# Packing the edge list as two 16-bit halves, an exact bf16 form of the first-row search, and a later schedule for the second windows

A Trainium2 kernel in Tile, reviewed for correctness before it was run.

## The reference

~~~python
import numpy as np
import jax
import jax.numpy as jnp
def _softmax(x, axis=-1):
    return jax.nn.softmax(x, axis=axis)
def _gelu(x):
    return jax.nn.gelu(x, approximate=True)
def _silu(x):
    return jax.nn.silu(x)
def _sigmoid(x):
    return jax.nn.sigmoid(x)
def _layernorm(x, axis=-1, eps=1e-05):
    m = jnp.mean(x, axis=axis, keepdims=True)
    v = jnp.var(x, axis=axis, keepdims=True)
    return (x - m) / jnp.sqrt(v + eps)
def _scatter_add(tgt, idx, src, axis=0):
    return tgt.at[idx].add(src)
def _segment_sum(src, seg, n):
    return jax.ops.segment_sum(src, seg, n)
kernel_name = 'mk_gnn_preln_d1_gnn_r8_1a4c0d'
def setup_inputs(seed: int=0):
    np.random.seed(seed)
    _w = jnp.asarray
    def _rec_inputs():
        import jax
        import jax.numpy as jnp
        _gk = jax.random.key(seed)
        x = -0.0005121 + 1.001 * jax.random.normal(jax.random.fold_in(_gk, 1), (6250, 64), jnp.float32)
        _s = jax.random.randint(jax.random.fold_in(_gk, 2), (100000,), 0, 6250, jnp.int32)
        _d = jax.random.randint(jax.random.fold_in(_gk, 3), (100000,), 0, 6250, jnp.int32)
        _loop = jnp.arange(6250, dtype=jnp.int32)
        src = jnp.concatenate([_s, _d, _loop])
        dst = jnp.concatenate([_d, _s, _loop])
        _o = jnp.argsort(dst, stable=True)
        src = src[_o]
        dst = dst[_o]
        edge_attr_64 = -8.16379e-05 + 0.999858 * jax.random.normal(jax.random.fold_in(_gk, 12), (206250, 64), jnp.float32)
        return (x, src, dst, edge_attr_64)
    x, src, dst, edge_attr_64 = _rec_inputs()
    def _L0_gnn_setup():
        import jax, jax.numpy as jnp
        import numpy as np
        N_NODES = 6250
        N_EDGES = 200000
        HID = 64
        key = jax.random.key(seed)
        ks = jax.random.split(key, 8)
        node_feat = jax.random.normal(ks[0], (N_NODES, HID), dtype=jnp.float32)
        edge_feat = jax.random.normal(ks[1], (N_EDGES, HID), dtype=jnp.float32)
        src = jax.random.randint(ks[2], (N_EDGES,), 0, N_NODES, dtype=jnp.int32)
        dst = jax.random.randint(ks[3], (N_EDGES,), 0, N_NODES, dtype=jnp.int32)
        s1 = 1.0 / np.sqrt(HID)
        s2 = 1.0 / np.sqrt(2 * HID)
        W1 = jax.random.uniform(ks[4], (HID, 2 * HID), jnp.float32, -s1, s1)
        b1 = jax.random.uniform(ks[5], (2 * HID,), jnp.float32, -s1, s1)
        W2 = jax.random.uniform(ks[6], (2 * HID, HID), jnp.float32, -s2, s2)
        b2 = jax.random.uniform(ks[7], (HID,), jnp.float32, -s2, s2)
        return {'node_feat': node_feat, 'edge_feat': edge_feat, 'src': src, 'dst': dst, 'W1': W1, 'b1': b1, 'W2': W2, 'b2': b2}
    _L0_gnn_all = _L0_gnn_setup()
    _L0_gnn_in = {k: v for k, v in _L0_gnn_all.items() if k in ('W1', 'b1', 'W2', 'b2')}
    del _L0_gnn_all
    return {'x': x, 'src': src, 'dst': dst, 'edge_attr_64': edge_attr_64, 'L0_gnn_W1': _L0_gnn_in['W1'], 'L0_gnn_b1': _L0_gnn_in['b1'], 'L0_gnn_W2': _L0_gnn_in['W2'], 'L0_gnn_b2': _L0_gnn_in['b2']}
def reference(x, src, dst, edge_attr_64, L0_gnn_W1, L0_gnn_b1, L0_gnn_W2, L0_gnn_b2):
    import jax
    import jax.numpy as jnp
    def _L0_gnn_ref(node_feat, edge_feat, src, dst, W1, b1, W2, b2):
        import jax, jax.numpy as jnp
        import numpy as np
        N_NODES = 6250
        N_EDGES = 200000
        HID = 64
        msg = node_feat[src] + edge_feat
        agg = jax.ops.segment_sum(msg, dst, num_segments=node_feat.shape[0])
        h = jax.nn.relu(agg @ W1 + b1)
        return h @ W2 + b2
    h = jnp.maximum(_layernorm(x, axis=-1), 0.0)
    x = x + _L0_gnn_ref(h, edge_attr_64, src, dst, L0_gnn_W1, L0_gnn_b1, L0_gnn_W2, L0_gnn_b2)
    return x
_drawn_inputs = setup_inputs
def setup_inputs(seed=0):
    import zlib
    import numpy as np
    out = dict(_drawn_inputs(seed))
    spreads = {}
    factors = {'L0_gnn_b1': 7.07, 'L0_gnn_b2': 3.761}
    for name, (base, spread) in spreads.items():
        noise = np.random.default_rng([zlib.crc32(name.encode()), seed]).standard_normal(out[name].shape)
        drawn = base * np.exp(spread * noise) if base else spread * noise
        out[name] = jnp.asarray(drawn.astype(out[name].dtype))
    for name, factor in factors.items():
        out[name] = (out[name] * factor).astype(out[name].dtype)
    return out
~~~

## The kernel before

This version passed the check below.

Parts that the change does not touch are left out, as marked.

~~~python
import struct
from contextlib import ExitStack
import concourse.bass as bass
import concourse.tile as tile
from concourse import mybir
from concourse.bass import ds
from concourse.masks import make_identity
from concourse._compat import with_exitstack
F32 = mybir.dt.float32
BF16 = mybir.dt.bfloat16
I32 = mybir.dt.int32
I16 = mybir.dt.int16
U8 = mybir.dt.uint8
F8 = mybir.dt.float8e5
F32R = mybir.dt.float32r
AF = mybir.ActivationFunctionType
OP = mybir.AluOpType
AX = mybir.AxisListType
PSUM = bass.MemoryType.PSUM
P = 128
N = 6250
E = 206250
D = 64
HID = 128
EPS = 1e-5
NP = 126
J = 8
G = -(-E // (P * J))
GN = 256
GB = 2
W = 42
CN = 42
JQ = 4
JP = 3
CT = JQ * JP
CE = CT * P
CQ = JP * P
QS = (0, 9, 20, 24)
WQ = 18
QP = 32
assert WQ <= QP and JQ * QP == 128 and QS[-1] + WQ == CN
WR = 64
WR_BITS = 6
ACOLS = N + W + WR
GP = 17
GA = G - GP
EA = GA * P * J
JL = 4
assert (E - (G - 1) * P * J) <= P * JL and J % JL == 0
HI = 49
LO_BITS = 7
DST_BITS = 13
V = 3
SLOTS = 127
NX = 14
BT = 84
BN = V * BT
NW = 23
SB = 3
ST = 6
STEPS = BT // ST
FRESH = 8
SC = ST * V
TURNS = (13, 8, 3)
UNPACK = (23, 22, 9, 8)
TURN = ((0, "k"), (1, "0"), (2, "1"), (2, "v"), (3, "p"))
SPLITS = (10, 15, 17)
CLEARS = (61, 47, 33, 19, 18)
SECOND = (7, 8, 9, 10, 11, 13, 14, 20, 22)
FIRST = 12
PART = (0, 0, 12, 12, 24, 24, 36, 36, HI)
CHUNKS = ((9, 9), (11, 11), (11, 11))
FEATS = 6
FIRST_CHUNKS = ((9, 9), (11, 11), (15, 15))
LAST_CHUNKS = ((5, 5), (9, 9), (11, 11))
HOT_AT = (3, 6, 10)
TAKE = (4, 0)
PLACE = (6, 3)
GATES = {9: 1, 11: 5}
MORE = {5: 2, 7: 2, 8: 3}
GROUPS = (1, 3)
LAST_GROUPS = (1, 5)
LAYERS = {10: 3, 5: 2}
BANK = 8
BTL = 84
PAIR = 2 * ST
WPC = 64
TILES = (NW - 1) * BT + BTL
NWIN = TILES - NX
NS = NWIN * V
IC = -(-NWIN // P)
PC = -(-IC // 2)
FAR = 16383
NC = NS // CN
CV = CN // V
assert NC * CN == NS and BN % CN == 0 and CV * V == CN and NX == CV
RC = P // JQ
NT = -(-NC // RC)
L1 = 256
NR = GN * P * J // L1 // P
Q1 = 64
QA = Q1 + P
assert Q1 % 32 == 0 and Q1 + 96 <= GA < QA
DUMP = N + 2
A8 = 8
WS = 4
WL = 2
WE = 4
MARK = 0x4300
DIGIT_BITS = 0x4200
ONE = 0x3c
TOP = 0x60
HOTS = 3
ROWS = 3
EB = 36
HT = 18
R = 7 * EB
assert EB % HT == 0 and HT % ST == 0 and 32 * WS == P and 32 * WL >= HI and STEPS % 2 == 0 and FRESH % 2 == 0
HEAD_US = 1.7
STEP_US = 1.04
GATHER_US = 2.0
WORDS_US = 1.7
LAND_US = 4.0
NEED_P = N - 31 * GP - 6
OPENING_US = 8.0
# ... lines 126 to 128 left out
def gnn_kernel(ctx: ExitStack, tc: tile.TileContext, x, src_t, dst_t, dst_g, edge, w1, b1, w2, b2, out):
# ... lines 130 to 133 left out
    NB = len(start) - 1
    pairs = [(start[b + 1] - start[b]) // 2 for b in range(NB)]
    assert max(pairs) == NP and 2 * sum(pairs) == N
    def nodes(b):
        return start[b + 1] - start[b]
# ... lines 139 to 143 left out
    consts = ctx.enter_context(tc.tile_pool(name="consts", bufs=1))
    dram = ctx.enter_context(tc.tile_pool(name="dram", bufs=1, space=bass.MemoryType.DRAM))
    ps = ctx.enter_context(tc.tile_pool(name="ps", bufs=2, space=PSUM))
    work = ctx.enter_context(tc.tile_pool(name="work", bufs=2))
    small = ctx.enter_context(tc.tile_pool(name="small", bufs=1))
    table = dram.tile([HI * P, D], F32, name="table")
    packed = dram.tile([QA * P * J, 1], I32, name="packed")
    packed_1 = dram.tile([(Q1 + 1) * P * J, 1], I32, name="packed_1")
    agg = consts.tile([P, ACOLS], F32, name="sums")
    h2 = consts.tile([P, HI, 2 * D], F32R, name="h2")
    kq = consts.tile([P, 2, R, 2, 2], BF16, name="kq")
    kv = consts.tile([P, R, 2, 2], BF16, name="kv")
    hotb = consts.tile([P, HOTS, HT, (WS + WL) * A8], I32, name="hotb")
    late = ctx.enter_context(tc.tile_pool(name="late", bufs=1))
    pools = [tc.tile_pool(name=n, bufs=1, reuse_waits="tile") for n in ("lists", "other")]
    pr = pools[0].__enter__()
    order = tc.manual_schedule()
    order.__enter__()
    firsts_i = small.tile([P, NR], I32, name="firsts_i")
    nc.sync.dma_start(firsts_i.unsqueeze(2), dst_g.rearrange("q h (r k) -> q (h r) k", k=L1)[:, :, 0:1])
    src = pr.tile([P, GA * J], I32, name="src")
    dstn = pr.tile([P, 2, P * J], I32, name="dstn")
    dst_rows = dst_g.rearrange("q h k -> (q h) k")
    nc.scalar.dma_start(src[:, :Q1 * J], src_t[:, :Q1 * J])
    nc.sync.dma_start(dstn[:Q1 + 1, 0], dst_rows[:Q1 + 1])
    firstp_i = small.tile([1, GP + GA % 2], I32, name="firstp_i")
    nc.scalar.dma_start(firstp_i.rearrange("o (q h k) -> o q h k", h=2, k=1),
                        dst_g[GA // 2:G // 2, :, 0:1].unsqueeze(0))
    xl = consts.tile([P, HI, D], F32, tag="x", name="xl")
    nc.gpsimd.memset(xl[:, HI - 1, :], 0.0)
    thirds = [(0, 16), (16, 32), (32, HI)]
    def load_x(k, queue):
        h0, h1 = thirds[k]
        h1 = min(h1, HI - 1)
        queue.dma_start(xl[:, h0:h1, :], x[h0 * P:h1 * P, :].rearrange("(h l) d -> l h d", l=P))
    nc.sync.dma_start(xl[:N % P, HI - 1, :], x[N - N % P:, :])
    load_x(0, nc.sync)
    zero = small.tile([P, 1], F32, name="zero")
    nc.vector.memset(zero, 0.0)
    starts = small.tile([1, NT * RC], F32, name="starts")
    nc.vector.memset(starts, 0.0)
    ones = consts.tile([P, P], F32, name="ones")
    nc.vector.memset(ones, 1.0)
    onesb = small.tile([P, P], BF16, name="onesb")
    nc.vector.memset(onesb, 1.0)
    minus = small.tile([P, P], BF16, name="minus")
    nc.vector.memset(minus, -1.0)
    root = small.tile([P, 1], F32, name="root")
    nc.scalar.activation(root, zero, AF.Sqrt)
    HW = V * P
    iota_hw = small.tile([P, IC + 1], F32, name="iota_hw")
    nc.gpsimd.iota(iota_hw, pattern=[[HW, IC + 1]], base=0, channel_multiplier=0,
                   allow_small_or_imprecise_dtypes=True)
    iota_v = pr.tile([P, P], F32, name="iota_v")
    nc.gpsimd.iota(iota_v, pattern=[[V, P]], base=-HW, channel_multiplier=0,
                   allow_small_or_imprecise_dtypes=True)
    nfirst = small.tile([P, IC], F32, name="nfirst")
    nc.gpsimd.iota(nfirst, pattern=[[HW, IC]], base=0, channel_multiplier=V,
                   allow_small_or_imprecise_dtypes=True)
    shift = consts.tile([P, 2 * P], F32, name="shift")
    nc.gpsimd.memset(shift, 0.0)
    ident = shift[:, P - 1:2 * P - 1]
    make_identity(nc, ident)
    iota = consts.tile([P, WR], F32, name="iota")
    nc.gpsimd.iota(iota, pattern=[[1, WR]], base=0, channel_multiplier=0,
                   allow_small_or_imprecise_dtypes=True)
    iota_a = consts.tile([P, A8], BF16, name="iota_a")
    nc.gpsimd.iota(iota_a, pattern=[[4, A8]], base=P, channel_multiplier=0,
                   allow_small_or_imprecise_dtypes=True)
    iota_w = consts.tile([P, WE], BF16, name="iota_w")
    nc.gpsimd.iota(iota_w, pattern=[[1, WE]], base=P, channel_multiplier=0,
                   allow_small_or_imprecise_dtypes=True)
    edge_w = small.tile([P, 4], F32, name="edge_w")
    for k, of in enumerate((1.0 - W, 0.5, WQ - 0.5)):
        nc.gpsimd.memset(edge_w[:, k:k + 1], of)
    needed = small.tile([1, GP], F32, name="needed")
    nc.gpsimd.iota(needed, pattern=[[31, GP]], base=NEED_P, channel_multiplier=0,
                   allow_small_or_imprecise_dtypes=True)
    begins_i = pr.tile([P, NC], I32, name="begins_i")
    nc.gpsimd.iota(begins_i, pattern=[[CV, NC]], base=P, channel_multiplier=-1)
    row_e = small.tile([1, JQ], F32, name="row_e")
    nc.gpsimd.iota(row_e, pattern=[[CQ, JQ]], base=0, channel_multiplier=0, allow_small_or_imprecise_dtypes=True)
    row_n = small.tile([1, RC, JQ], F32, name="row_n")
    for q in range(JQ):
        nc.gpsimd.iota(row_n[:, :, q], pattern=[[CN, RC]], base=QS[q], channel_multiplier=0,
                       allow_small_or_imprecise_dtypes=True)
    iota_q = small.tile([P, CQ], I16, name="iota_q")
    nc.gpsimd.iota(iota_q, pattern=[[CN, CQ]], base=CN - 1, channel_multiplier=0)
    select = consts.tile([P, W], F32, name="select")
    nc.gpsimd.memset(select, 1.0)
    for q in range(JQ):
        part = select[q * QP:(q + 1) * QP, :]
        nc.gpsimd.affine_select(part, part, pattern=[[1, W]], compare_op=OP.is_equal, fill=0.0, base=-QS[q],
                                channel_multiplier=-1)
        nc.gpsimd.affine_select(part, part, pattern=[[0, W]], compare_op=OP.is_ge, fill=0.0, base=WQ - 1,
                                channel_multiplier=-1)
    below = small.tile([P, P], BF16, name="below")
    nc.gpsimd.affine_select(below, onesb, pattern=[[1, P]], compare_op=OP.is_gt, fill=0.0,
                            base=0, channel_multiplier=-1)
    srcl = pr.tile([P, 2, P, J], I32, name="srcl")
    squares_at, rows_at, junk_at = 0, HI * D, ACOLS - L1 // 2
    stat_at = rows_at + 11 * L1
    assert stat_at + 4 * HI <= junk_at
    parts = [(0, Q1), (Q1, GA)]
    srcf = src.bitcast(F32)
    pts = {}
    def src_turn(k):
        a, z = parts[k]
        nc.scalar.activation(srcf[:, a * J:z * J], src[:, a * J:z * J], AF.Copy)
        pts[k] = ps.tile([P, J, P], F32, tag="pc", name="psrc")
        for j in range(J):
            nc.tensor.transpose(pts[k][:z - a, j, :], srcf.rearrange("p (g j) -> p g j", j=J)[:, a:z, j], ident)
    def src_copy(k):
        a, z = parts[k]
        nc.scalar.activation(srcl[:z - a, k], pts[k][:z - a].rearrange("q j p -> q p j"), AF.Copy)
    def set_by_scalar(part, of):
        p, n = part.shape[0], part.shape[1:]
        nc.scalar.activation(part, zero[:p].to_broadcast([p, n[0]]) if len(n) == 1 else
                             zero[:p].unsqueeze(2).to_broadcast([p, *n]), AF.Copy, bias=of)
    src_turn(0)
    set_by_scalar(srcl[Q1:Q1 + 32, 0].rearrange("q p j -> q (p j)"), float(FAR << DST_BITS))
    firsts = small.tile([P, NR], F32, name="firsts")
    nc.vector.tensor_copy(firsts, firsts_i)
    from_hw = pr.tile([P, NR, IC + 1], BF16, name="from_hw")
    nc.vector.tensor_tensor(from_hw, firsts.unsqueeze(2).to_broadcast([P, NR, IC + 1]),
                            iota_hw.unsqueeze(1).to_broadcast([P, NR, IC + 1]), op=OP.is_ge)
    n_hw = small.tile([P, NR], F32, name="n_hw")
    nc.vector.tensor_reduce(n_hw, from_hw, AX.X, OP.add)
    rest = small.tile([P, NR], F32, name="rest")
    nc.vector.scalar_tensor_tensor(rest, n_hw, -float(HW), firsts, op0=OP.mult, op1=OP.add)
    in_hw = pr.tile([P, NR, IC], BF16, name="in_hw")
    nc.vector.tensor_tensor(in_hw, from_hw[:, :, :IC], from_hw[:, :, 1:], op=OP.subtract)
    less = pr.tile([P, NR, P], BF16, tag="less", name="less")
    nc.vector.tensor_tensor(less, rest.unsqueeze(2).to_broadcast([P, NR, P]),
                            iota_v.unsqueeze(1).to_broadcast([P, NR, P]), op=OP.is_lt)
    pf = ps.tile([P, IC], F32, tag="po", name="pf", bufs=1)
    for c in range(NR):
        nc.tensor.matmul(pf, minus, from_hw[:, c, :IC], start=(c == 0), stop=False)
        nc.tensor.matmul(pf, less[:, c, :], in_hw[:, c, :], start=False, stop=(c == NR - 1))
    bank = ps.tile([P, 512], F32, name="bank", bufs=1)
    nc.vector.memset(bank, 0.0)
    row = small.tile([P, IC], F32, name="row")
    nc.vector.tensor_scalar(row, pf, float(P * NR - 1), 0.0, op0=OP.add, op1=OP.max)
    row_i = small.tile([P, IC], I32, name="row_i")
    nc.vector.tensor_copy(row_i, row)
    middle = small.tile([P, IC], F32, name="middle")
    nc.vector.tensor_scalar(middle, row, float(L1), float(L1 // 2), op0=OP.mult, op1=OP.add)
    nhalf = small.tile([P, IC], F32, name="nhalf")
    nc.vector.tensor_scalar(nhalf, nfirst, -1.0, 0.5, op0=OP.mult, op1=OP.add)
    inside = small.tile([P, PC + 1], F32, name="inside")
    begins = small.tile([P, NC], F32, name="begins")
    identb = consts.tile([P, P], BF16, name="identb")
    gate = [None]
    def gather(rows, source, index, op=OP.bypass):
        ins = nc.gpsimd.indirect_dma_start(out=rows, out_offset=None, in_=source,
                                           in_offset=bass.IndirectOffsetOnAxis(ap=index, axis=0), compute_op=op)
        if gate[0] is not None:
            tc.add_manual_dep(ins.ins, gate[0].ins.name,
                              mybir.DependencyInfo(mybir.DependencyClass.Sync, mybir.DependencyReason.ANTI),
                              reason="a gather begins behind the feature sums")
            gate[0] = None
    limit = small.tile([P, IC], F32, name="limit")
    nc.gpsimd.memset(limit[:, :4], float(Q1 * P * J))
    nc.gpsimd.memset(limit[:, 4:], float(EA))
    first = small.tile([P, IC, 2], F32, name="first")
    first_i = small.tile([P, IC], I32, name="first_i")
    rows_of = {}
# ... lines 311 to 318 left out
    def place(i0, n):
        to = first[:, i0:i0 + n, 0]
        nc.vector.scalar_tensor_tensor(to, first[:, i0:i0 + n, 1], -0.5, middle[:, i0:i0 + n],
                                       op0=OP.mult, op1=OP.add)
        nc.vector.tensor_tensor(first_i[:, i0:i0 + n], to, limit[:, i0:i0 + n], op=OP.min)
    rel = consts.tile([P, NT * RC, JQ, JP], BF16, name="rel")
    dst_p = consts.tile([P, GP, J], I32, name="dst_p")
    rel_p = dst_p.bitcast(F32)
    base_i = consts.tile([1, GP], I32, name="base_i")
    row2 = small.tile([P, GP], F32, name="row2")
    starts_i = small.tile([1, NC], I32, name="starts_i")
    cols = small.tile([P, NT + 1], F32, name="cols")
    cols_i = small.tile([P, NT], I32, name="cols_i")
    known = {}
    def chunk_starts(c0, c1, tag="po", bufs=1):
        px = ps.tile([P, GN], F32, tag=tag, name="pstart", bufs=bufs)
# ... lines 335 to 339 left out
    def chunk_rows(c0, c1):
        px = known.pop(("s", c0))
        s = starts[:, c0:c1]
        nc.vector.tensor_scalar(s, px[:1, :c1 - c0], float(G * P * J - CE), None, op0=OP.min)
        nc.vector.tensor_copy(starts_i[:, c0:c1], s)
    def chunk_quarters(t0, t1):
        n = (t1 - t0) * RC
        assert n <= JP * RC
        quarters = late.tile([P, JP * RC, JQ], F32, tag="dstq", bufs=2, name="quarters")[0:1, :n]
        nc.vector.tensor_tensor(quarters, starts[:, t0 * RC:t1 * RC].unsqueeze(2).to_broadcast([1, n, JQ]),
                                row_e.unsqueeze(1).to_broadcast([1, n, JQ]), op=OP.add)
        known["q", t0] = quarters
    def chunk_columns(t0, t1, tag="po", bufs=1):
        px = ps.tile([P, NT + 1], F32, tag=tag, name="pcols", bufs=bufs)
# ... lines 354 to 360 left out
    def chunk_index(t0, t1):
        px = known.pop(("t", t0))
        nc.vector.tensor_copy(cols_i[:, t0:t1], px[:, t0:t1])
        nc.vector.tensor_scalar(cols[:, t0:t1], px[:, t0:t1], -float(CN), float(CN * EA), op0=OP.mult, op1=OP.add)
        if t0 == 0:
            nc.vector.tensor_copy(cols[:, NT:], px[:, NT:])
    pvs = {}
    dsts = {}
    def fetch_dst(t):
        dsts[t] = late.tile([P, CQ], I32, tag="dstq", bufs=2, name="dstq")
# ... lines 371 to 377 left out
    def chunk_turn(t):
        relq = known.pop(("n", t)).rearrange("r (p k) -> r k p", k=JP)
        pt = ps.tile([P, JP, P], F32, tag="po", name="pdst", bufs=1)
# ... lines 381 to 394 left out
    def load_chunk(u, k):
# ... lines 396 to 403 left out
        if k < n:
            feats[u][k] = work.tile([P, CT, D], F32, name="feat", bufs=FEATS)
# ... lines 406 to 412 left out
    def chunk_hot(u):
        _, c, n, _ = units[u]
        hot_of[u] = work.tile([P, GB, CT, WQ], F32, tag="hotf", name="hotf")
# ... lines 416 to 465 left out
    def group_hot(g):
        n = tiles_of(g)
        hot_g[g] = spare["hotp"][g % GB]
        nc.vector.tensor_tensor(hot_g[g][:, :n], rel_p[:, g - GA, :n].unsqueeze(2).to_broadcast([P, n, W]),
                                iota[:, :W].unsqueeze(1).to_broadcast([P, n, W]), op=OP.is_equal)
    def sum_group(g, tiles):
        b = g % GB
# ... lines 473 to 478 left out
        sum_p = spare["sum_p"][:, b, :]
        nc.scalar.activation(sum_p, pa, AF.Copy)
        to_add.append((g, sum_p))
    def read_bases(g, n):
        got = nc.values_load_multi_w_load_instructions(
            base_i[0:1, g - GA:g - GA + n], engines=[mybir.EngineType.DVE], min_val=0, max_val=N - 1,
            skip_runtime_bounds_check_because="clamped to 0 .. N - 1 where base_i is written")[1]
        bases.update({g + i: got[i] for i in range(n)})
# ... lines 487 to 490 left out
    def wide(a, h0, h1):
        return a[:, h0:h1].unsqueeze(2).to_broadcast([P, h1 - h0, D])
    def norm_mean(k):
        h0, h1 = thirds[k]
        nc.vector.tensor_reduce(mean[:, h0:h1], xh[:, h0:h1], AX.X, OP.add)
    def norm_center(k):
        h0, h1 = thirds[k]
        nc.vector.scalar_tensor_tensor(xh[:, h0:h1], wide(mean, h0, h1), -1.0 / D, xh[:, h0:h1], op0=OP.mult, op1=OP.add)
        part = agg[:, squares_at + h0 * D:squares_at + h1 * D].rearrange("p (h d) -> p h d", d=D)
        nc.scalar.activation(part, xh[:, h0:h1], AF.Square)
# ... lines 501 to 504 left out
    def norm_root():
        nc.vector.tensor_scalar(var, var, 1.0 / D, EPS, op0=OP.mult, op1=OP.add)
        nc.scalar.activation(t, var, AF.Sqrt)
    def norm_scale():
        nc.vector.reciprocal(rs, t)
        nc.vector.tensor_tensor(t, rs, rs, op=OP.mult)
        nc.vector.tensor_tensor(t, t, var, op=OP.mult)
        nc.vector.tensor_scalar(t, t, -0.5, 1.5, op0=OP.mult, op1=OP.add)
        nc.vector.tensor_tensor(rs, rs, t, op=OP.mult)
    def norm_h(k):
        h0, h1 = thirds[k]
        nc.vector.scalar_tensor_tensor(xh[:, h0:h1], xh[:, h0:h1], 0.0, wide(rs, h0, h1), op0=OP.max, op1=OP.mult)
        nc.sync.dma_start(table.rearrange("(l h) d -> l h d", l=P)[:, h0:h1, :], xh[:, h0:h1])
    uppers = {}
    def split_upper(k):
        h0, h1 = thirds[k]
        at = squares_at + 4 * L1 + h0 * D
        upper = agg[:, at:at + (h1 - h0) * D].rearrange("p (h d) -> p h d", d=D)
        nc.vector.tensor_scalar(upper.bitcast(I32), xh[:, h0:h1].bitcast(I32), -4096, None, op0=OP.bitwise_and)
        nc.scalar.activation(h2[:, h0:h1, :D], upper, AF.Copy)
        uppers[k] = upper
    def split_lower(k):
        h0, h1 = thirds[k]
        nc.vector.tensor_tensor(h2[:, h0:h1, D:], xh[:, h0:h1], uppers.pop(k), op=OP.subtract)
    def clear(k, n):
        c = start[SB + 1]
        a, z = c + (ACOLS - c) * k // n, c + (ACOLS - c) * (k + 1) // n
        nc.scalar.activation(agg[:, a:z], zero.to_broadcast([P, z - a]), AF.Copy)
    for i in range(6):
        fetch_row(i)
    def src_merge(k):
        n = (Q1 + 1, P)[k]
        nc.vector.scalar_tensor_tensor(dstn[:n, k], dstn[:n, k], DST_BITS, srcl[:n, k].rearrange("q p j -> q (p j)"),
                                       op0=OP.logical_shift_left, op1=OP.bitwise_or)
    fixed = hotb[96:].rearrange("p b i w -> p (b i) w").bitcast(F32)
    src_copy(0)
    load_x(1, nc.scalar)
    set_by_scalar(srcl[96:, 1].rearrange("q p j -> q (p j)"), float(FAR << DST_BITS))
    set_by_scalar(fixed[:, :, WS * A8:], four_bytes(TOP))
    set_by_scalar(fixed[:, :, :WS * A8], four_bytes(ONE))
    src_merge(0)
    nc.sync.dma_start(packed_1.rearrange("(q k) o -> q (k o)", k=P * J), dstn[:Q1 + 1, 0])
    load_x(2, nc.sync)
    nc.sync.dma_start(src[:, Q1 * J:], src_t[:, Q1 * J:GA * J])
    nc.sync.dma_start(dstn[:, 1], dst_rows[Q1:QA])
    nc.vector.memset(inside, 0.0)
    nc.vector.tensor_scalar(begins_i, begins_i, P - 1, None, op0=OP.bitwise_and)
    nc.vector.tensor_scalar(begins, begins_i, 0, None, op0=OP.is_equal)
    nc.vector.tensor_copy(identb, ident)
    norm_mean(0)
# ... lines 555 to 561 left out
    w1s = consts.tile([P, HID], F32, name="w1s")
    nc.sync.dma_start(w1s[:D, :], w1)
    nc.sync.dma_start(w1s[D:, :], w1)
    w2s = consts.tile([HID, D], F32, name="w2s")
    nc.sync.dma_start(w2s, w2)
    b1s = consts.tile([HID, 1], F32, name="b1s")
    nc.sync.dma_start(b1s, b1.rearrange("(p o) -> p o", o=1))
    b2s = consts.tile([NP, D], F32, name="b2s")
    nc.sync.dma_start(b2s, b2.partition_broadcast(NP))
    src_p = consts.tile([P, GP * J], I32, name="src_p")
    nc.sync.dma_start(src_p, src_t[:, GA * J:])
    nc.sync.dma_start(dst_p, dst_t.rearrange("p (g j) -> p g j", j=J)[:, GA:, :])
    for e in range(J // JL):
        part, of = slice(e * P * JL // J, (e + 1) * P * JL // J), slice((G - 1) * J + e * JL, (G - 1) * J + (e + 1) * JL)
        nc.sync.dma_start(src_p[part, (GP - 1) * J:(GP - 1) * J + JL], src_t[:P * JL // J, of])
        nc.sync.dma_start(dst_p[part, GP - 1, :JL], dst_t[:P * JL // J, of])
    parts_of = {}
    def load_h(g):
        parts_of[g] = work.tile([P, J, D], F32, name="pfeat", bufs=ROWS)
        n = tiles_of(g)
        rows = edge[g * P * J:g * P * J + P * n, :].rearrange("(p e j) d -> e p (j d)", e=J // n, j=n)
        for e in range(J // n):
            nc.sync.dma_start(parts_of[g][e * P * n // J:(e + 1) * P * n // J, :n].rearrange("p j d -> p (j d)"),
                              rows[e])
    for g in range(GA, GA + ROWS):
        load_h(g)
    def table_rows(index, tmp):
        nc.vector.tensor_scalar(tmp, index, LO_BITS, None, op0=OP.logical_shift_right)
        nc.vector.tensor_scalar(index, index, P - 1, None, op0=OP.bitwise_and)
        nc.vector.scalar_tensor_tensor(index, index, float(HI), tmp, op0=OP.mult, op1=OP.add)
    def find_groups():
        nc.vector.tensor_scalar(base_i, row2[0:1, :], 0.0, float(N - 1), op0=OP.max, op1=OP.min)
        nc.vector.tensor_tensor(rel_p, dst_p, row2.unsqueeze(2).to_broadcast([P, GP, J]), op=OP.subtract)
    words_of = {}
    def fetch_words(i0, n, p, index):
        words_of[i0] = late.tile([P, 2, P], I32, name="words", bufs=2)
# ... lines 598 to 603 left out
    def unpack(i0, n, p, base, checked):
        words = words_of.pop(i0)[:p, :n]
        code = late.tile([P, 3, 2, 2, P], I16, name="code")
        both = code[:p, 0, :, :n]
        low = words.bitcast(I16).rearrange("p i (s o) -> p i s o", o=2)[..., 0]
        node = late.tile([P, 2, P], I32, name="node")[:p, :n]
        near = late.tile([P, 2, P], I16, name="near")[:p, :n]
        other = late.tile([P, 2, P], I16, name="other")[:p, :n]
        at_k = (i0 + 1) // 2
        def fields():
            nc.vector.tensor_scalar(both[:, 0], low, P - 1, None, op0=OP.bitwise_and)
            nc.vector.tensor_scalar(both[:, 1], low, LO_BITS, (1 << DST_BITS - LO_BITS) - 1,
                                    op0=OP.logical_shift_right, op1=OP.bitwise_and)
        def offsets():
            nc.vector.tensor_scalar(node, words, DST_BITS, None, op0=OP.logical_shift_right)
            for i in range(n):
                nc.vector.tensor_scalar(near[:, i], node[:, i], base[:, i:i + 1], float(V),
                                        op0=OP.subtract, op1=OP.min)
            nc.vector.tensor_scalar(near, near, -1.0, 1.0, op0=OP.max, op1=OP.add)
        def inside_of():
            nc.vector.tensor_scalar(near, near, V, None, op0=OP.bitwise_and)
            nc.vector.tensor_scalar(other[:checked, :, :SLOTS], near[:checked, :, :SLOTS], 0.0, 0.0, op0=OP.is_gt,
                                    op1=OP.add, accum_out=inside[:checked, at_k:at_k + 1])
        def digits():
            nc.vector.tensor_scalar(code[:p, 1, :, :n], both, 0x1c, MARK, op0=OP.bitwise_and, op1=OP.bitwise_or)
            nc.vector.tensor_scalar(code[:p, 2, :, :n], both, 5, MARK, op0=OP.logical_shift_right, op1=OP.bitwise_or)
            nc.vector.tensor_scalar(both, both, 3, 10, op0=OP.bitwise_and, op1=OP.logical_shift_left)
            nc.vector.tensor_scalar(both, both, DIGIT_BITS, None, op0=OP.bitwise_or)
            value = both[:, 1].bitcast(BF16)
            nc.vector.tensor_tensor(value, value, near, op=OP.mult)
            for i in range(n):
                unpacked[i0 + i] = code[:p, :, :, i].bitcast(BF16)
        return offsets, inside_of, fields, digits
    turned = {}
    def turn_keys(i, p):
        code = unpacked[i]
        pk = ps.tile([P, 512], F32, tag="pv", name="pk").rearrange("s (q i k) -> s q i k", q=2, k=2)
# ... lines 641 to 644 left out
    def turn_values(i, p):
        code = unpacked.pop(i)
        pw = ps.tile([P, 512], F32, tag="po", name="pw", bufs=1)[:, :2 * P].rearrange("s (i k) -> s i k", k=2)
# ... lines 648 to 656 left out
    def key_copies(i, q, cols):
        pk = turned["k", i] if q == 0 else turned.pop(("k", i))
        for a, n, at in in_ring(cols):
            nc.scalar.activation(
                kq[:, q, at:at + n].rearrange("s i k o -> s (i k) o"),
                pk[:, q, a:a + n].rearrange("s i k -> s (i k)").unsqueeze(2).to_broadcast([P, 2 * n, 2]),
                AF.Copy)
    def value_powers(i, cols):
        pw = turned.pop(("v", i))
        for a, n, at in in_ring(cols):
            nc.scalar.activation(
                kv[:, at:at + n].rearrange("s i k o -> s (i k) o"),
                pw[:, a:a + n].rearrange("s i k -> s (i k)").unsqueeze(2).to_broadcast([P, 2 * n, 2]),
                AF.Copy)
    def turn(i, p, cols):
        turn_keys(i, p)
# ... lines 673 to 679 left out
    SX = (SB + 1) * BT - NX
# ... lines 681 to 684 left out
    second_n = consts.tile([1, NX], I32, name="second_n")
    second_b = small.tile([NX, 1], F32, name="second_b")
    flags = {}
    def second_ends():
        ends = small.tile([P, IC + 1], F32, name="ends")
        nc.vector.memset(ends[:, IC:], float(EA))
        nc.vector.tensor_scalar(ends[:, :IC], first[:, :, 0], float(EA), None, op0=OP.min)
        pn = ps.tile([P, IC], F32, tag="po", name="pnext", bufs=1)
# ... lines 693 to 695 left out
    def second_flags():
        ends, pn = flags["ends"], flags.pop("next")
        flag = small.tile([P, IC], BF16, name="flag")
        nc.vector.scalar_tensor_tensor(flag, pn, -float(SLOTS), ends[:, :IC], op0=OP.add, op1=OP.is_gt)
        flags["flag"] = flag
    def second_ranks():
        flag = flags["flag"]
        prk = ps.tile([P, IC], F32, tag="po", name="prk", bufs=1)
# ... lines 704 to 708 left out
    def second_picks():
        flag, ends, prk = flags["flag"], flags["ends"], flags.pop("rank")
        fl = small.tile([P, 4, IC], F32, name="fl")
# ... lines 712 to 717 left out
        pick = late.tile([P, IC, NX], F32, tag="part", name="pick")
# ... lines 719 to 721 left out
    def second_words():
        pick, of = flags["pick"], flags["of"]
        px = ps.tile([P, 3], F32, tag="po", name="pxn", bufs=1)
# ... lines 725 to 727 left out
    def second_found():
        px = flags.pop("found")
        second_i = small.tile([NX, 1], I32, name="second_i")
        nc.vector.tensor_copy(second_i, px[:NX, 1:2])
        nc.vector.tensor_scalar(second_b, px[:NX, 0:1], float(V), None, op0=OP.subtract)
        second_d = small.tile([NX, 1], F32, name="second_d")
        nc.vector.tensor_copy(second_d, px[:NX, 2:3])
        flags["i"], flags["nodes"] = second_i, second_d
    def second_turn():
        pn = ps.tile([P, NX], F32, tag="po", name="psecond", bufs=1)
# ... lines 738 to 743 left out
    RP = 4
    bad = small.tile([P, 2 + 2 * RP], F32, name="bad")
    sums_of = small.tile([P, 3], F32, name="sums_of")
    found = small.tile([1, 5], F32, name="found")
    def outside(k):
        over = ps.tile([P, 512], F32, tag="po", name="over", bufs=1)[:, :GP * J]
        nc.scalar.activation(over, rel_p.rearrange("p g j -> p (g j)"), AF.Relu, scale=1.0 if k else -1.0,
                             bias=edge_w[:, 0:1] if k else 0.0, accum_out=bad[:, k:k + 1])
    def inside_rel(n):
# ... lines 753 to 755 left out
        over = ps.tile([P, 512], F32, tag="po", name="over", bufs=1)[:, :m]
        nc.scalar.activation(over, a, AF.Sign, scale=-1.0 if k else 1.0, bias=edge_w[:, 1 + k:2 + k],
                             accum_out=bad[:, 2 + n:3 + n])
    def limits():
# ... lines 760 to 764 left out
        pb = ps.tile([P, 3], F32, tag="po", name="pb", bufs=1)
        nc.tensor.matmul(pb, ones, sums_of, start=True, stop=True)
        known["b"] = pb
    odd_i = small.tile([1, 1], I32, name="odd_i")
# ... lines 769 to 776 left out
    NSTEP = -(-TILES // ST)
    codes = {}
    hots = {}
    AHEAD = 2
    def encode(k):
        c, n = k * EB % R, min(EB, TILES - k * EB)
        at = work.tile([P, EB, 2, A8], BF16, name="at", bufs=1)
        of = work.tile([P, EB, 2, WE], BF16, name="of", bufs=1)
# ... lines 785 to 806 left out
    def count(n):
        t0 = (n - 1) * ST
        m = min(PAIR, TILES - t0)
        pc = ps.tile([P, 1024], F32, tag="pc", name="pc")
# ... lines 811 to 828 left out
    def products(b, a, z):
        if a == 0:
            pvs[b] = ps.tile([P, 512], F32, tag="pv", name="pv")[:, :columns_of_block(b)]
# ... lines 832 to 834 left out
    after = consts.tile([P, HI * D], F32, tag="x", name="after")
    XB = 4
# ... lines 837 to 853 left out
    SECONDS = [(SB + 1) * STEPS + FRESH + 1 + 4 * k for k in range(-(-NX // 2))]
# ... lines 855 to 896 left out
    def mlp_hidden(b, k=0):
        n = start[b + 1] - start[b]
        made[b >= NW] = start[b + 1]
        ph = ps.tile([P, BN], F32, tag="pc" if k else "po", name="ph", bufs=2 if k else 1)
# ... lines 901 to 903 left out
    def mlp_product(b, k=0):
        hid = outs[b]
        po = ps.tile([P, 2, D], F32, tag="pc" if k else "po", name="po", bufs=2 if k else 1)
# ... lines 907 to 909 left out
    def mlp_add(b):
        assert b in biased
        y = xs_of[b][:pairs[b]]
        nc.vector.tensor_tensor(y, outs.pop(b)[:pairs[b]], y, op=OP.add)
    def mlp_store(b):
        stored.add(b)
        nc.sync.dma_start(out[start[b]:start[b + 1], :].rearrange("(p k) d -> p k d", k=2), xs_of[b][:pairs[b]])
    queue = []
    pool = [0.0]
    def fetch_h(g):
        if g not in parts_of:
            load_h(g)
        for j in range(tiles_of(g)):
            queue.append((GATHER_US, lambda j=j: gather(
                parts_of[g][:, j, :], table[:, :], src_p[:, (g - GA) * J + j:(g - GA) * J + j + 1], OP.add)))
        queue.append((0.0, lambda: fetched.setdefault(g, pool[0])))
    fetched = {}
# ... lines 927 to 954 left out
    firstp = small.tile([1, GP], F32, name="firstp")
    nc.vector.tensor_copy(firstp, firstp_i[:, GA % 2:])
    pe = ps.tile([P, GP], F32, tag="po", name="pe", bufs=1)
    nc.tensor.matmul(pe, ones[0:1, :], firstp, start=True, stop=True)
# ... lines 959 to 961 left out
    seek(6, 1)
    nc.scalar.activation(row2, pe, AF.Copy)
    src_copy(1)
    for f in unpack_pair(0):
        f()
    turn(0, P, columns(0))
    place(2, 5)
    src_merge(1)
    chunk_starts(0, 2 * RC, "pc", 2)
    turn_keys(1, P)
    norm_scale()
    chunk_rows(0, 2 * RC)
    chunk_quarters(0, 2)
    everything = packed.rearrange("(q k) o -> q (k o)", k=P * J)
    nc.sync.dma_start(everything[Q1:], dstn[:, 1])
    nc.sync.dma_start(everything[:Q1], dstn[:Q1, 0])
    seek(7, 3)
    chunk_columns(0, 2, "pc", 2)
# ... lines 980 to 984 left out
    rows_of_tiles(0)
    pools[0].__exit__(None, None, None)
    ring = ctx.enter_context(pools[1]).tile([P, HI, (STEPS + FRESH) * SC], F32R, name="ring")
    turn_values(1, P)
# ... lines 989 to 996 left out
    src_hi = late.tile([P, GP * J], I32, tag="part", name="src_hi")
# ... lines 998 to 1000 left out
    before = {
        2: [lambda: [fetch_h(g) for g in range(GA, GA + ROWS)], lambda: seek(11, 2)],
        4: [lambda: seek(13, 2)],
        5: [lambda: chunk_nodes(0)],
# ... lines 1005 to 1020 left out
    for k in range(3):
        before.setdefault(SPLITS[k], []).append(lambda k=k: split_upper(k))
        before.setdefault(SPLITS[k] + 1, []).append(lambda k=k: split_lower(k))
    for n, f in zip(SECOND, (second_ends, second_flags, second_ranks, second_picks, second_words, second_found, second_fetch, second_turn, second_nodes)):
        before.setdefault(n, []).append(f)
    def deadline(c):
# ... lines 1027 to 1041 left out
    for i in range(2, IC):
# ... lines 1043 to 1045 left out
        if i > 1 and i % 2 == 0:
# ... lines 1047 to 1049 left out
            unpack_later(steps, lambda i=i: unpack_pair(i))
        assert n <= (NW - 1) * STEPS + 7
        turn_later(n, i, P, columns(i))
    n = 27
    assert n + TURN[-1][0] <= deadline(SX)
    unpack_later([n - k for k in (4, 3, 2, 1)], lambda: unpack(2 * PC, 1, NX, second_b, NX))
    turn_later(n, 2 * PC, NX, [(0, NX, SX)])
# ... lines 1057 to 1071 left out
    def at_step(step, f, *a):
        later.setdefault(step, []).append(lambda: f(*a))
    def mlp(m, n, late):
        for k, f in zip((0, late, late + 1, late + 2), (mlp_hidden, mlp_product, mlp_add, mlp_store)):
            at_step(n + k, f, m)
    for b in range(NW):
# ... lines 1078 to 1086 left out
        else:
            at_step(NSTEP - 2, take_sums, b)
    h_next = GA
    def add_later(n):
        upto = h_next
# ... lines 1092 to 1097 left out
        at_step(n, f)
    assert len(PART) == FRESH + 1
    for n in range(NSTEP):
        b, s = block_of(n)
# ... lines 1102 to 1182 left out
    with tc.If(odd > 0):
# ... lines 1184 to 1186 left out
        top = small.tile([P, 2, 2], F32, name="top")
        dst4 = [work.tile([P, P * J // 2], I32, tag="feat", bufs=FEATS, name="dst4") for _ in range(4)]
        for k in range(4):
            nc.sync.dma_start(dst4[k], dst_g[:, k // 2, k % 2 * (P * J // 2):(k % 2 + 1) * (P * J // 2)])
        wides = [work.tile([1, G], dt, tag="hotf", name="wides") for dt in (F32, I32)]
        for which in (OP.min, OP.max):
# ... lines 1193 to 1195 left out
            diag2 = work.tile([P, P, 2], F32, tag="pfeat", bufs=ROWS, name="diag2")
            nc.vector.tensor_tensor(diag2, ident.unsqueeze(2).to_broadcast([P, P, 2]),
                                    top[:, :, 0].unsqueeze(1).to_broadcast([P, P, 2]), op=OP.mult)
            pe2 = ps.tile([P, GN], F32, tag="po", name="pe2", bufs=1)
# ... lines 1200 to 1206 left out
        with tc.For_i(0, G, 1) as g:
            feat = work.tile([P, J, D], F32, tag="pfeat", bufs=ROWS, name="feat2")
            hsrc = work.tile([P, J, D], F32, tag="pfeat", bufs=ROWS, name="hsrc")
# ... lines 1210 to 1212 left out
            index = work.tile([P, J], I32, name="index", bufs=1)
            nc.sync.dma_start(index, src_t[:, ds(g * J, J)])
            index_hi = work.tile([P, J], I32, name="index_hi", bufs=1)
            table_rows(index, index_hi)
            dst_1 = work.tile([P, J], I32, name="dst_1", bufs=1)
            nc.sync.dma_start(dst_1, dst_t[:, ds(g * J, J)])
            left = work.tile([P, J], F32, name="left", bufs=1)
# ... lines 1220 to 1225 left out
            with tc.For_i(0, more, 1) as w:
                hot = work.tile([P, J, WR], F32, tag="pfeat", bufs=ROWS, name="hotr")
# ... lines 1228 to 1230 left out
                pr2 = ps.tile([D, WR], F32, tag="po", name="pr2", bufs=1)
# ... lines 1232 to 1243 left out
def kernel(x, src, dst, edge_attr_64, L0_gnn_W1, L0_gnn_b1, L0_gnn_W2, L0_gnn_b2):
# ... lines 1245 to 1268 left out
    args = [nc.dram_tensor(f"in_{k}", a.shape, mybir.dt.from_np(a.dtype), kind="ExternalInput").ap()
            for k, a in arrays.items()]
    args.append(nc.dram_tensor("out_y", (N, D), F32, kind="ExternalOutput").ap())
# ... lines 1272 to 1276 left out
~~~

## The change

The change drops the vector-engine merge of source and destination. The destination row is loaded as int32, and ScalarE writes the turned source index straight into the upper 16 bits of each word, so `unpack` reads node and source as int16 views. The first-row search is shifted by 256 so that its comparison operands are exact in bf16 and can be read in pairs. The second-window chain and its unpack and turn move to later steps, away from the crowded opening.

~~~diff
--- before.py
+++ after.py
@@ -65,9 +65,9 @@
 UNPACK = (23, 22, 9, 8)
 TURN = ((0, "k"), (1, "0"), (2, "1"), (2, "v"), (3, "p"))
 SPLITS = (10, 15, 17)
 CLEARS = (61, 47, 33, 19, 18)
-SECOND = (7, 8, 9, 10, 11, 13, 14, 20, 22)
+SECOND = (14, 15, 16, 17, 18, 20, 21, 27, 29)
 FIRST = 12
 PART = (0, 0, 12, 12, 24, 24, 36, 36, HI)
 CHUNKS = ((9, 9), (11, 11), (11, 11))
 FEATS = 6
@@ -90,8 +90,9 @@
 NS = NWIN * V
 IC = -(-NWIN // P)
 PC = -(-IC // 2)
 FAR = 16383
+assert N < FAR < 1 << 15
 NC = NS // CN
 CV = CN // V
 assert NC * CN == NS and BN % CN == 0 and CV * V == CN and NX == CV
 RC = P // JQ
@@ -164,9 +165,9 @@
     src = pr.tile([P, GA * J], I32, name="src")
     dstn = pr.tile([P, 2, P * J], I32, name="dstn")
     dst_rows = dst_g.rearrange("q h k -> (q h) k")
     nc.scalar.dma_start(src[:, :Q1 * J], src_t[:, :Q1 * J])
-    nc.sync.dma_start(dstn[:Q1 + 1, 0], dst_rows[:Q1 + 1])
+    nc.sync.dma_start(dstn[:Q1, 0], dst_rows[:Q1])
     firstp_i = small.tile([1, GP + GA % 2], I32, name="firstp_i")
     nc.scalar.dma_start(firstp_i.rearrange("o (q h k) -> o q h k", h=2, k=1),
                         dst_g[GA // 2:G // 2, :, 0:1].unsqueeze(0))
     xl = consts.tile([P, HI, D], F32, tag="x", name="xl")
@@ -191,12 +192,12 @@
     root = small.tile([P, 1], F32, name="root")
     nc.scalar.activation(root, zero, AF.Sqrt)
     HW = V * P
     iota_hw = small.tile([P, IC + 1], F32, name="iota_hw")
-    nc.gpsimd.iota(iota_hw, pattern=[[HW, IC + 1]], base=0, channel_multiplier=0,
+    nc.gpsimd.iota(iota_hw, pattern=[[HW, IC + 1]], base=2 * P, channel_multiplier=0,
                    allow_small_or_imprecise_dtypes=True)
-    iota_v = pr.tile([P, P], F32, name="iota_v")
-    nc.gpsimd.iota(iota_v, pattern=[[V, P]], base=-HW, channel_multiplier=0,
+    iota_v = pr.tile([P, P], BF16, name="iota_v")
+    nc.gpsimd.iota(iota_v, pattern=[[V, P]], base=2 * P - HW, channel_multiplier=0,
                    allow_small_or_imprecise_dtypes=True)
     nfirst = small.tile([P, IC], F32, name="nfirst")
     nc.gpsimd.iota(nfirst, pattern=[[HW, IC]], base=0, channel_multiplier=V,
                    allow_small_or_imprecise_dtypes=True)
@@ -239,9 +240,9 @@
                                 channel_multiplier=-1)
     below = small.tile([P, P], BF16, name="below")
     nc.gpsimd.affine_select(below, onesb, pattern=[[1, P]], compare_op=OP.is_gt, fill=0.0,
                             base=0, channel_multiplier=-1)
-    srcl = pr.tile([P, 2, P, J], I32, name="srcl")
+    words_at = dstn.bitcast(I16).rearrange("q k (p j o) -> q k p j o", j=J, o=2)
     squares_at, rows_at, junk_at = 0, HI * D, ACOLS - L1 // 2
     stat_at = rows_at + 11 * L1
     assert stat_at + 4 * HI <= junk_at
     parts = [(0, Q1), (Q1, GA)]
@@ -254,29 +255,33 @@
         for j in range(J):
             nc.tensor.transpose(pts[k][:z - a, j, :], srcf.rearrange("p (g j) -> p g j", j=J)[:, a:z, j], ident)
     def src_copy(k):
         a, z = parts[k]
-        nc.scalar.activation(srcl[:z - a, k], pts[k][:z - a].rearrange("q j p -> q p j"), AF.Copy)
+        nc.scalar.activation(words_at[:z - a, k, :, :, 1], pts[k][:z - a].rearrange("q j p -> q p j"), AF.Copy)
     def set_by_scalar(part, of):
         p, n = part.shape[0], part.shape[1:]
         nc.scalar.activation(part, zero[:p].to_broadcast([p, n[0]]) if len(n) == 1 else
                              zero[:p].unsqueeze(2).to_broadcast([p, *n]), AF.Copy, bias=of)
     src_turn(0)
-    set_by_scalar(srcl[Q1:Q1 + 32, 0].rearrange("q p j -> q (p j)"), float(FAR << DST_BITS))
+    set_by_scalar(dstn[Q1:Q1 + 32, 0], float(FAR))
+    set_by_scalar(dstn[96:, 1], float(FAR))
     firsts = small.tile([P, NR], F32, name="firsts")
-    nc.vector.tensor_copy(firsts, firsts_i)
+    nc.vector.tensor_scalar(firsts, firsts_i, float(2 * P), None, op0=OP.add)
     from_hw = pr.tile([P, NR, IC + 1], BF16, name="from_hw")
     nc.vector.tensor_tensor(from_hw, firsts.unsqueeze(2).to_broadcast([P, NR, IC + 1]),
                             iota_hw.unsqueeze(1).to_broadcast([P, NR, IC + 1]), op=OP.is_ge)
     n_hw = small.tile([P, NR], F32, name="n_hw")
     nc.vector.tensor_reduce(n_hw, from_hw, AX.X, OP.add)
-    rest = small.tile([P, NR], F32, name="rest")
-    nc.vector.scalar_tensor_tensor(rest, n_hw, -float(HW), firsts, op0=OP.mult, op1=OP.add)
+    rest = small.tile([P, NR, 2], BF16, name="rest")
+    nc.vector.scalar_tensor_tensor(rest, n_hw.unsqueeze(2).to_broadcast([P, NR, 2]), -float(HW),
+                                   firsts.unsqueeze(2).to_broadcast([P, NR, 2]), op0=OP.mult, op1=OP.add)
     in_hw = pr.tile([P, NR, IC], BF16, name="in_hw")
     nc.vector.tensor_tensor(in_hw, from_hw[:, :, :IC], from_hw[:, :, 1:], op=OP.subtract)
     less = pr.tile([P, NR, P], BF16, tag="less", name="less")
-    nc.vector.tensor_tensor(less, rest.unsqueeze(2).to_broadcast([P, NR, P]),
-                            iota_v.unsqueeze(1).to_broadcast([P, NR, P]), op=OP.is_lt)
+    nc.vector.tensor_tensor(less.rearrange("q c (p o) -> q c p o", o=2),
+                            rest.unsqueeze(2).to_broadcast([P, NR, P // 2, 2]),
+                            iota_v.rearrange("q (p o) -> q p o", o=2).unsqueeze(1).to_broadcast([P, NR, P // 2, 2]),
+                            op=OP.is_lt)
     pf = ps.tile([P, IC], F32, tag="po", name="pf", bufs=1)
     for c in range(NR):
         nc.tensor.matmul(pf, minus, from_hw[:, c, :IC], start=(c == 0), stop=False)
         nc.tensor.matmul(pf, less[:, c, :], in_hw[:, c, :], start=False, stop=(c == NR - 1))
@@ -302,10 +307,10 @@
                               mybir.DependencyInfo(mybir.DependencyClass.Sync, mybir.DependencyReason.ANTI),
                               reason="a gather begins behind the feature sums")
             gate[0] = None
     limit = small.tile([P, IC], F32, name="limit")
-    nc.gpsimd.memset(limit[:, :4], float(Q1 * P * J))
-    nc.gpsimd.memset(limit[:, 4:], float(EA))
+    set_by_scalar(limit[:, :4], float(Q1 * P * J))
+    set_by_scalar(limit[:, 4:], float(EA))
     first = small.tile([P, IC, 2], F32, name="first")
     first_i = small.tile([P, IC], I32, name="first_i")
     rows_of = {}
     def fetch_row(i):
@@ -531,23 +536,17 @@
         a, z = c + (ACOLS - c) * k // n, c + (ACOLS - c) * (k + 1) // n
         nc.scalar.activation(agg[:, a:z], zero.to_broadcast([P, z - a]), AF.Copy)
     for i in range(6):
         fetch_row(i)
-    def src_merge(k):
-        n = (Q1 + 1, P)[k]
-        nc.vector.scalar_tensor_tensor(dstn[:n, k], dstn[:n, k], DST_BITS, srcl[:n, k].rearrange("q p j -> q (p j)"),
-                                       op0=OP.logical_shift_left, op1=OP.bitwise_or)
     fixed = hotb[96:].rearrange("p b i w -> p (b i) w").bitcast(F32)
     src_copy(0)
     load_x(1, nc.scalar)
-    set_by_scalar(srcl[96:, 1].rearrange("q p j -> q (p j)"), float(FAR << DST_BITS))
     set_by_scalar(fixed[:, :, WS * A8:], four_bytes(TOP))
     set_by_scalar(fixed[:, :, :WS * A8], four_bytes(ONE))
-    src_merge(0)
     nc.sync.dma_start(packed_1.rearrange("(q k) o -> q (k o)", k=P * J), dstn[:Q1 + 1, 0])
     load_x(2, nc.sync)
     nc.sync.dma_start(src[:, Q1 * J:], src_t[:, Q1 * J:GA * J])
-    nc.sync.dma_start(dstn[:, 1], dst_rows[Q1:QA])
+    nc.sync.dma_start(dstn[:GA - Q1, 1], dst_rows[Q1:GA])
     nc.vector.memset(inside, 0.0)
     nc.vector.tensor_scalar(begins_i, begins_i, P - 1, None, op0=OP.bitwise_and)
     nc.vector.tensor_scalar(begins, begins_i, 0, None, op0=OP.is_equal)
     nc.vector.tensor_copy(identb, ident)
@@ -604,19 +603,18 @@
     def unpack(i0, n, p, base, checked):
         words = words_of.pop(i0)[:p, :n]
         code = late.tile([P, 3, 2, 2, P], I16, name="code")
         both = code[:p, 0, :, :n]
-        low = words.bitcast(I16).rearrange("p i (s o) -> p i s o", o=2)[..., 0]
-        node = late.tile([P, 2, P], I32, name="node")[:p, :n]
+        halves = words.bitcast(I16).rearrange("p i (s o) -> p i s o", o=2)
+        node, low = halves[..., 0], halves[..., 1]
         near = late.tile([P, 2, P], I16, name="near")[:p, :n]
         other = late.tile([P, 2, P], I16, name="other")[:p, :n]
         at_k = (i0 + 1) // 2
         def fields():
             nc.vector.tensor_scalar(both[:, 0], low, P - 1, None, op0=OP.bitwise_and)
             nc.vector.tensor_scalar(both[:, 1], low, LO_BITS, (1 << DST_BITS - LO_BITS) - 1,
                                     op0=OP.logical_shift_right, op1=OP.bitwise_and)
         def offsets():
-            nc.vector.tensor_scalar(node, words, DST_BITS, None, op0=OP.logical_shift_right)
             for i in range(n):
                 nc.vector.tensor_scalar(near[:, i], node[:, i], base[:, i:i + 1], float(V),
                                         op0=OP.subtract, op1=OP.min)
             nc.vector.tensor_scalar(near, near, -1.0, 1.0, op0=OP.max, op1=OP.add)
@@ -965,9 +963,8 @@
     for f in unpack_pair(0):
         f()
     turn(0, P, columns(0))
     place(2, 5)
-    src_merge(1)
     chunk_starts(0, 2 * RC, "pc", 2)
     turn_keys(1, P)
     norm_scale()
     chunk_rows(0, 2 * RC)
@@ -1049,9 +1046,9 @@
                 0, (WORDS_US * 2, lambda: fetch_pair(i))))
             unpack_later(steps, lambda i=i: unpack_pair(i))
         assert n <= (NW - 1) * STEPS + 7
         turn_later(n, i, P, columns(i))
-    n = 27
+    n = 38
     assert n + TURN[-1][0] <= deadline(SX)
     unpack_later([n - k for k in (4, 3, 2, 1)], lambda: unpack(2 * PC, 1, NX, second_b, NX))
     turn_later(n, 2 * PC, NX, [(0, NX, SX)])
     for t in range(1, NT):
~~~

## The check

The check is the build for the chip, then a run in the instruction-level simulator with its race detector on. The run must end, and the outputs must be finite and agree with the reference within bounds. The ways it can end:

A. it passes
B. a data race: two accesses to the same memory (SBUF, PSUM or DRAM) that nothing orders, a PSUM bank conflict among them
C. a semaphore race: a wait that different increments can meet, or an increment or clear that is not ordered with a wait and can change what the wait sees
D. deadlock or hang: instructions wait on each other for ever, whether the build finds the cycle, the simulator stops, or the run times out
E. NaN or inf turns up in an output or on the way
F. wrong values: finite, but they differ from the reference by more than the check allows
G. a read of memory that was never written or still holds another tile's data, or an access out of bounds
H. the build refuses the kernel: no space, an operand or instruction that the hardware rules do not allow, or a check of the builder such as low-precision accumulation
I. the chip stops the program with an error

## The review, before the run

**Packed words.** `dstn[:Q1, 0]` is loaded by DMA. ScalarE sets rows 64..95 to FAR, and `src_copy(0)` then writes `words_at[:64, 0, :, :, 1]`. On a little-endian word that is the upper half, and dst < 6250 leaves it zero beforehand.
- For k=1, FAR goes into rows 96..127, then the DMA writes rows 0..120 (GA − Q1 = 121), then `src_copy(1)`. These are overlapping writes of one tile in program order, so Tile orders them.
- Rows 121..127 stay FAR. Row 64 of `packed_1` is FAR.
- `limit` is 65536 or EA = 189440. A 128-word read from either stays inside FAR rows.
- Every row stored to `packed` or `packed_1` has been written. Safe.

**Unpack.** `halves[..., 0]` is dst or 16383, positive in int16. FAR gives near = 3, then 4, and `4 & 3 = 0`, as before. `halves[..., 1]` is the source, and its masks still hold. Dropping the `node` tile removes a slot. Safe.

**Search in bf16.** `iota_v` runs from −128 to 253. `rest` is first + 256 − 384·n_hw, which is −128..255 for windows that count. Both ranges are exact in bf16. For dst ≥ 5760 the count is capped and `rest` can round (up to 361), but `in_hw` is zero there. `less` has three free dimensions of 8, 64 and 2 with matching broadcasts. Safe.

**ScalarE output.** The int16 writes go to SBUF, so the PSUM rule on narrow writes does not apply. `limit` moving to ScalarE is ordered by its readers. Safe.

**Opening pool.** `pr` only shrinks. `ring` reuses it after the stores of `dstn`, as before.

**Second-window schedule.** This place deserves the least trust. `unpack` takes `code`, `near` and `other` from `late`, whose `bufs=1` gives each tag one slot. `code` is held until `turn_values` of the last window set in it.
- The second windows write `near` at n−4 and `code` at n−2, and read `code` last at n+2 (`(2, "v")`).
- With n = 27, `near` was held over 23..26 and `code` over 25..29.
- With n = 38, `near` is held over 34..37 and `code` over 36..40.

Pair 2 (i = 2, 3) uses the same slots. Tile 256 is counted by about step 43 (`t0 = (n - 1) * ST`), and keys, powers, encode and hots come before that. So pair 2's `code` must be written in the thirties at the latest.

That `code` must then stay until i = 3 is turned. i = 3 fills columns 398..525 of a ring of R = 252. It therefore overwrites columns up to 273 and cannot be copied before `encode(7)`. A turn near its own need, about step 66 less the lead, would come in the fifties.

The old n = 27 could only fit if pair 2's `code` was first written after step 29. The new 36..40 then falls inside pair 2's life. Under `manual_schedule`, VectorE would wait at the second `fields` for a release that needs `turn_values(3)`. On PE that turn stands behind counts that need later VectorE work, so the wait is a cycle. The escape would be hidden code that turns i = 3 by about step 34.

**PSUM tag `po`, `bufs=1`.** The second chain holds this slot across steps 14–15, 16–17, 18–20 and 27–29, where it used to hold 7–8, 9–10, 11–13 and 20–22. Any chunk, limit or MLP tile of that tag first written inside a new interval could block in the same way, if the chain's read that frees the slot needs work behind that write. Those steps are not all visible.

**Asserts.** `n + TURN[-1][0] <= deadline(SX)` needs a deadline of at least 41. SX = 322 lies in the encode group that starts at step 48, so this probably holds.

Values and memory look sound. The doubt is slot lifetime, which Tile would find at build.

Chances: A 33%, B 2%, C 1%, D 52%, E 1%, F 3%, G 2%, H 5%, I 1%.

Forecast: D

## The result

The version deadlocked.

~~~text
DeadlockException: Deadlock detected!
Tile code_1270 (needed by I-1316, InstTensorScalarPtr from kernel.py::613) is waiting for a slot of tag 'code' (without tag= or offset=, a tile's tag is its name) of pool 'late' (bufs=1); all of that tag's slots are held by code_1163.
Tile feat_1428 (needed by I-1429, InstDMACopy from kernel.py::411) is waiting for a slot of tag 'feat' (without tag= or offset=, a tile's tag is its name) of pool 'work' (bufs=6); all of that tag's slots are held by feat_1051, feat_1065, feat_1084, feat_1098, feat_1363, feat_1377.
If the tiles on a line above must be live at the same time, raise bufs= for their tag or give some of them another tag.
  line 1269, in kernel: with tile.TileContext(nc) as tc:
~~~

## The repair

A later version passed the same check. Against the failing version:

~~~diff
--- before.py
+++ after.py
@@ -181,19 +181,19 @@
     load_x(0, nc.sync)
     zero = small.tile([P, 1], F32, name="zero")
     nc.vector.memset(zero, 0.0)
     starts = small.tile([1, NT * RC], F32, name="starts")
     nc.vector.memset(starts, 0.0)
     ones = consts.tile([P, P], F32, name="ones")
     nc.vector.memset(ones, 1.0)
     onesb = small.tile([P, P], BF16, name="onesb")
     nc.vector.memset(onesb, 1.0)
-    minus = small.tile([P, P], BF16, name="minus")
+    minus = pr.tile([P, P], BF16, name="minus")
     nc.vector.memset(minus, -1.0)
     root = small.tile([P, 1], F32, name="root")
     nc.scalar.activation(root, zero, AF.Sqrt)
     HW = V * P
     iota_hw = small.tile([P, IC + 1], F32, name="iota_hw")
     nc.gpsimd.iota(iota_hw, pattern=[[HW, IC + 1]], base=2 * P, channel_multiplier=0,
                    allow_small_or_imprecise_dtypes=True)
     iota_v = pr.tile([P, P], BF16, name="iota_v")
     nc.gpsimd.iota(iota_v, pattern=[[V, P]], base=2 * P - HW, channel_multiplier=0,
@@ -596,19 +596,20 @@
         words_of[i0] = late.tile([P, 2, P], I32, name="words", bufs=2)
         for i in range(n):
             gather(words_of[i0][:p, i, :], packed_1[:, :] if i0 < 4 else packed[:, :], index[i])
     def fetch_pair(i0):
         n = min(2, IC - i0)
         fetch_words(i0, n, P, [first_i[:, i:i + 1] for i in range(i0, i0 + n)])
     unpacked = {}
     def unpack(i0, n, p, base, checked):
         words = words_of.pop(i0)[:p, :n]
-        code = late.tile([P, 3, 2, 2, P], I16, name="code")
+        code = (late.tile([P, 3, 2, 2, P], I16, name="code") if i0 < 2 * PC else
+                late.tile([P, 3, 2, 1, P], I16, name="code_2"))
         both = code[:p, 0, :, :n]
         halves = words.bitcast(I16).rearrange("p i (s o) -> p i s o", o=2)
         node, low = halves[..., 0], halves[..., 1]
         near = late.tile([P, 2, P], I16, name="near")[:p, :n]
         other = late.tile([P, 2, P], I16, name="other")[:p, :n]
         at_k = (i0 + 1) // 2
         def fields():
             nc.vector.tensor_scalar(both[:, 0], low, P - 1, None, op0=OP.bitwise_and)
             nc.vector.tensor_scalar(both[:, 1], low, LO_BITS, (1 << DST_BITS - LO_BITS) - 1,
~~~

## Which parts matter

Each of these was run through the same check:

- only the part of the repair at lines 190 to 190 (from `minus = small.tile([P, P], BF16, name="minus")`) of the failing version: deadlocked, as before
- only the part of the repair at lines 605 to 605 (from `code = late.tile([P, 3, 2, 2, P], I16, name="code")`) of the failing version: was refused by the build ("ValueError: Not enough space for pool "other" with 75.8125 kb per partition, max_allocated=0 in MemoryType.SB. There was 75.6875 kb per partition left /   Pool allocated at kernel.py:985 /   line 1271, in kernel: gnn_kernel(tc, *args)")

## Why

**The fault.** `n = 38` moved the second-window unpack into a stretch where the only slot of tag `code` is still in use. `code = late.tile([P, 3, 2, 2, P], I16, name="code")` is shared by ordinary window pairs and the second windows, and pool `late` has `bufs=1`.

The slot is taken at the first write. Counting from line 605, line 613 of the message is `nc.vector.tensor_scalar(both[:, 0], low, P - 1, ...)`, the first line of `fields`. It is released after the last read, `turn_values` of the last window in the tile (`unpacked.pop(i)`).

The second windows run `offsets, inside_of, fields, digits` at steps n−4 to n−1 and are turned from n, with values at n+2. With n = 27 `code` is held over steps 25 to 29. With n = 38 it is held over 36 to 40.

**Waiter and holder in code order.** `code_1163` has the lower number and was written first. `code_1270` waits at its first write.

The waiter is very probably the second-window tile:
- Its number and the waiting I-1316 are only 46 apart. That suits creation at step 34 and first write at 36. An ordinary pair with the offsets in `UNPACK = (23, 22, 9, 8)` would have 14 steps between.
- With those offsets, a pair first writing `code` within 36 to 40 would hold `near` across step 34. The second windows' `offsets` would then block there even after the repair, which leaves `near` shared. The repaired version passed.

The holder is then an ordinary pair, unpacked but not yet fully turned. Pair 0 is turned before the step loop, so pair 2 is the natural candidate. The scheduling lines for the pairs are left out, so that is inferred, and a pair whose steps lie closer together than those in `UNPACK` is not excluded as the waiter.

Under `tc.manual_schedule()` VectorE stops at the second `fields`. The holder's remaining turn very probably comes later in the code and stands on PE behind work that itself needs later VectorE instructions, so that the slot is never freed.

**The `feat` line.** `feat_1363` and `feat_1377` carry numbers above I-1316, so chunk loads went on past the stuck point until all six slots were full. No line of the repair touches `feat` or pool `work`, and the whole repair passed. This wait follows from the first; it needs no cure of its own.

**The repair.** The `code_2` line gives the second windows (`i0 == 2 * PC`) a tag of their own, so no wait between the two tiles remains. This cures the fault, because each lifetime now has its own storage.

The line cannot stand alone. `code_2` takes 3·2·1·128·2 bytes, 1.5 KB per partition. Run by itself it was refused: pool "other" needs 75.8125 KB and 75.6875 KB were left, 128 bytes short.

Moving `minus` from `small` to `pr` frees 256 bytes, since `pr` is closed before `ring` is allocated. By itself it deadlocked as before. It only pays for the new slot.

**No part in it.** The repair leaves the 16-bit halves, the bf16 search and the dropped `src_merge` as they were, and the result passes.

**Not settled.** No run shows whether another `n` would fit the single slot, or what moving `SECOND` contributed apart from `n`. The exact steps of pair 2 and the full chain from PE back to VectorE are also not shown.

## On a chip

Nothing reaches the chip: the message is raised while the kernel is being built, on leaving `tile.TileContext(nc)`, so no program comes out. This rests on the tool message; no run on a chip is shown.

## The review in hindsight

The review chose D and named the cause. The deciding step was to set the two lifetimes side by side: "With n = 27, `near` was held over 23..26 and `code` over 25..29" against "`code` over 36..40", and then to ask when pair 2 needs the same slot.

Its prediction that "VectorE would wait at the second `fields`" matches line 613. Its escape, hidden code that turns i = 3 by about step 34, was left open fairly, since those lines are left out.

The `po` doubt did not appear in the message. The full `feat` slots were not foreseen, but they are a consequence.

Its finding that "Values and memory look sound" is borne out, because the repair leaves those parts alone and passes.

## What to carry to other kernels

When a stage moves to other steps in a manually ordered schedule, list every single-slot tag it writes, with the step of its first write and of its last access, read or write, and compare that span with every other user of the tag. An assert on the deadline, such as `n + TURN[-1][0] <= deadline(SX)`, says nothing about slots. A separate tag removes the wait but costs memory, so count the bytes: here the new slot did not fit until another tile moved to a pool that closes early.
